# A change to a kernel

A Trainium2 kernel in raw Bass. Each change is traced through the code before it is run; then its result is given, and at the end why.

## The inputs

From the reference program:

~~~python
kernel_name = 'mk_audio_tower_d1_tok_audfeat4096_r4_b67b80'
~~~

The reference program's inputs, by name, type and shape:

~~~text
x: float32 [32, 256, 256]
L0_tok_W_proj: float32 [1024, 1024]
L0_tok_b_proj: float32 [1024]
L0_tok_ln_g: float32 [1024]
L0_tok_ln_b: float32 [1024]
L0_tok_W_wgen: float32 [1024, 40]
L0_tok_b_wgen: float32 [40]
L0_tok_W_ff: float32 [1024, 1024]
L0_tok_b_ff: float32 [1024]
L0_attn_w_qkv: float32 [1536, 1024]
L0_attn_b_qkv: float32 [1536]
L0_attn_w_o: float32 [1024, 512]
L0_attn_b_o: float32 [1024]
L0_ffn_up: float32 [16, 64, 256]
L0_ffn_down: float32 [16, 256, 64]
L0_ffn_perm: int32 [1024]
~~~

## The kernel

This version passes the check below. Parts that the changes do not touch are left out, as marked.

~~~python
import concourse.bass as bass
from concourse import mybir
from contextlib import ExitStack
BATCH, FRAMES, CHANNELS, STRIDE = 32, 256, 256, 4
SEQ = FRAMES // STRIDE
D = CHANNELS * STRIDE
TOKENS = BATCH * SEQ
P = 128
KB = D // P
N = 512
CH = TOKENS // N
TILES = N // P
TAPS, CONV_HEADS = 5, 8
LOGITS = TAPS * CONV_HEADS
PART = 512
HEAD = 64
PAIRS = PART // P
# ... lines 18 to 21 left out
B_PROJ, LN_G, LN_B, B_FF, B_O, B_Q, B_K, B_V, B_GEN = 0, 8, 16, 24, 32, 40, 44, 48, 52
VECS = 53
UNITS = TILES * CONV_HEADS
ROW = P + TAPS - 1
BAND = SEQ * (ROW + 1) + SEQ
def audio_tower(nc, x_t, w_proj, w_ff, w_gen, w_qkv_t, w_o_t, up, down, vecs, perm, *outs):
# ... lines 28 to 34 left out
    band_s = nc.dram_tensor("band_s", [CH, UNITS * BAND], F32, kind="Internal").ap()
    ctx = ExitStack()
    with ctx:
        base = (nc.sbuf_base + 63) // 64 * 64
        def place(name, shape, dt, at):
            return nc.alloc_sbuf_tensor_at(name, shape, dt, offset=base + at)
        def sem(name):
            return ctx.enter_context(nc.semaphore(name))
        KIB = 1024
        R1, R2, CONST = 0, 64 * KIB, 128 * KIB
        STAGE = CONST + 7 * KIB
        LNT = STAGE + 8 * KIB
        E = LNT + 10 * KIB
        ident = place("ident", [P, P], F32, CONST)
        fold = place("fold", [P, LOGITS], F32, CONST + 1792)
        mean_w = place("mean_w", [P, P], F32, CONST + 512)
# ... lines 51 to 65 left out
        stage = place("stage", [P, 4, N], F32, STAGE)
        wg_raw = place("wg_raw", [P, KB, LOGITS], F32, LNT + 6 * KIB)
        wgs = place("wgs", [P, KB, LOGITS], F32, LNT + 8 * KIB)
        c_bc = place("c_bc", [P, LOGITS], F32, CONST + 6688)
        ccol = place("ccol", [P, 1], F32, CONST + 6848)
        diagc = place("diagc", [P, LOGITS], F32, CONST + 6880)
        acc = place("acc", [P, N], F32, LNT)
# ... lines 73 to 78 stand in the diff
        xa_l = place("xa_l", [P, KB, N], F32R, E + 16 * KIB)
        xs = place("xs", [P, KB, N], F32, R2)
        ho = place("ho", [P, KB, N], F32, R2 + 16 * KIB)
        zero = place("zero", [P, UNITS * BAND // P], F32, R2 + 48 * KIB)
        mean_t = place("mean_t", [P, N], F32, E + 52 * KIB)
        db0 = place("db0", [P, KB, N], F32, R2 + 32 * KIB)
# ... lines 85 to 87 left out
        db_late = place("db_late", [P, KB, N], F32, R1)
# ... lines 89 to 93 left out
        ar = place("ar", [P, 2, N // 2], F32, E + 8 * KIB)
# ... lines 95 to 101 left out
        fo = [place(f"fo{i}", [P, N], F32, at)
              for i, at in enumerate((E + 50 * KIB, E + 52 * KIB, LNT + 2 * KIB, LNT + 4 * KIB))]
        sq0 = place("sq0", [P, 2, N], F32, E + 32 * KIB)
        dc = place("dc", [P, KB, N], F32, R1 + 16 * KIB)
# ... lines 106 to 115 stand in the diff
        pr = place("pr", [P, 2, N // 2], F32, E + 40 * KIB)
        pt = place("pt", [P, 2, N // 2], F32, E + 44 * KIB)
# ... lines 118 to 123 stand in the diff
        vs0 = place("vs0", [P, PAIRS, N], F32, LNT)
        h2 = [place(f"h2_{i}", [P, KB, N], F32, E + 32 * i * KIB) for i in range(2)]
        up_f = place("up_f", [P, KB, FF_MID], F32, R1)
        dn_f = place("dn_f", [P, KB * FFB, FF_IN], F32, R1 + 32 * KIB)
        gt = [place(f"gt{i}", [P, FFB, N], F32, at) for i, at in enumerate((R2, R1 + 40 * KIB))]
# ... lines 129 to 131 left out
        dd = place("dd", [P, KB, N], F32, R2 + 48 * KIB)
        mtd = [place(f"mtd{i}", [P, N], F32, at) for i, at in enumerate((E + 48 * KIB, R2 + 8 * KIB))]
        rtd = [place(f"rtd{i}", [P, N], F32, at) for i, at in enumerate((E + 50 * KIB, R2 + 10 * KIB))]
        bank = [ctx.enter_context(nc.psum_tensor(f"bank{i}", [P, N], F32)) for i in range(8)]
# ... lines 136 to 154 stand in the diff
        sm5, exp5, skewed = (sem(s) for s in ("sm5", "exp5", "skewed"))
        band_ld = [[sem(f"band_ld{n}{i}") for i in range(2)] for n in range(2)]
        yt_mm, at_mm, yt_ev, ar_ev = (
            sem(s) for s in ("yt_mm", "at_mm", "yt_ev", "ar_ev"))
        cv_mm, cv_hi, cv_lo, ff_mm, ff_ev, ff_add = (
            sem(s) for s in ("cv_mm", "cv_hi", "cv_lo", "ff_mm", "ff_ev", "ff_add"))
        res_ld = [sem(f"res_ld{i}") for i in range(2)]
        fo_st = [sem(f"fo_st{i}") for i in range(4)]
        c_ld, xc_sc, xc_hi, xc_lo, xc_used = (sem(s) for s in ("c_ld", "xc_sc", "xc_hi", "xc_lo", "xc_used"))
        v_mm, v_ev, qk_mm, q_ev, k_ev = (
            sem(s) for s in ("v_mm", "v_ev", "qk_mm", "q_ev", "k_ev"))
        s_mm, s_masked, s_max, s_sub, s_exp, s_sum, s_rec, s_norm = (
            sem(s) for s in ("s_mm", "s_masked", "s_max", "s_sub", "s_exp", "s_sum", "s_rec", "s_norm"))
        pt_mm, pt_ev, pv_mm, vo_ev, vo_st = (
            sem(s) for s in ("pt_mm", "pt_ev", "pv_mm", "vo_ev", "vo_st"))
        vs_ld, vs_hi, vs_lo, vs_used, o_mm, o_ev = (
            sem(s) for s in ("vs_ld", "vs_hi", "vs_lo", "vs_used", "o_mm", "o_ev"))
        o_ld = [[sem(f"o_ld{i}{g}") for g in range(2)] for i in range(2)]
# ... lines 173 to 193 left out
        def weight_units():
            units = []
            for half in range(2):
                for k in range(KB):
                    cols = slice(half * N, half * N + N)
                    units.append((w_proj[k * P:(k + 1) * P, cols], wp_h[:, k, cols], wp_l[:, k, cols], "v"))
            for half in range(2):
                for k in range(KB):
# ... lines 202 to 216 stand in the diff
        lo_before = [[sum(1 for u in units[:n] if u[3] == who) for n in range(len(units) + 1)] for who in "vg"]
        def one_seq(x, s):
            return x.rearrange("p (t s q) -> p s t q", s=2, q=SEQ)[:, s]
        def cv_out(n, h, s):
            return bank[cv_banks(n, h)[s]][:, 0:N // 2].rearrange("p (t q) -> p t q", q=SEQ)
        def wait_units(e, upto):
            if lo_before[0][upto]:
# ... lines 224 to 246 stand in the diff
        def split3(pe, o, w_hl, x_hl, start, stop):
            (wh, wl), (xh, xl) = w_hl, x_hl
# ... lines 249 to 251 left out
        def ln_sum_pool(g, L, blk):
            g.tensor_tensor(acc[:, :], blk(0), blk(1), ALU.add).then_inc(ln_sum, 1)
            for k in range(2, KB):
                since(g, ln_sum, L, 7, k - 1)
                g.tensor_tensor(acc[:, :], acc[:, :], blk(k), ALU.add).then_inc(ln_sum, 1)
        def ln_mean_pe(pe, L):
            since(pe, ln_sum, L, 7, 7)
            since(pe, ln_std, L - 1, 1, 1)
            pe.matmul(bank[LN_BANK][:, :], mean_w[:, :], acc[:, :], start=True, stop=True).then_inc(ln_mean, 1)
        def ln_center_dve(v, L, k, src, dst):
            if k == 0:
                since(v, ln_mean, L, 1, 1)
            v.tensor_tensor(dst, src, bank[LN_BANK][:, :], ALU.subtract).then_inc(ln_d, 1)
        def ln_square_act(act, L, k, d):
            since(act, ln_d, L, 8, k + 1)
            if k >= 2:
                since(act, ln_vac, L, 7, max(1, k - 2))
            act.activation(squares(L)[:, k % 2, :], d, ACT.Square).then_inc(ln_sq, 1)
        def squares(L):
            return sq0 if isinstance(L, int) and L in (CH - 1, CH) else sq
        def ln_var_add(g, L, k):
            since(g, ln_sq, L, 8, k + 1)
            if k > 1:
                since(g, ln_vac, L, 7, k - 1)
            t, at = (sq8, k) if L >= 3 * CH - 2 else (squares(L), k % 2)
            g.tensor_tensor(vacc[:, :], t[:, 0, :] if k == 1 else vacc[:, :], t[:, at, :],
                            ALU.add).then_inc(ln_vac, 1)
        def ln_var_pool(g, L):
            for k in range(1, KB):
                ln_var_add(g, L, k)
# ... lines 282 to 293 left out
        def stat_sum_pool(g, L, k, blk):
            if k > 1:
                since(g, ln_sum, L, 7, k - 1)
            g.tensor_tensor(acc[:, :], blk(0) if k == 1 else acc[:, :], blk(k), ALU.add).then_inc(ln_sum, 1)
        def stat_copy_act(act, L, S):
# ... lines 299 to 301 left out
            act.activation(mean_t[:, :], bank[LN_BANK][:, :], ACT.Copy).then_inc(st_copied, 1)
        def stat_center(e, L, S, k, src):
# ... lines 304 to 307 left out
            elif L < 3 * CH - 2 and k >= 2:
                since(e, ln_vac, L, 7, max(1, k - 2))
            dst = sq8[:, k, :] if L >= 3 * CH - 2 else sq[:, k % 2, :]
            e.tensor_tensor(dst, src, mean_t[:, :], ALU.subtract).then_inc(ln_d, 1)
        def stat_square_act(act, L, k):
# ... lines 313 to 321 stand in the diff
            for t in range(TILES):
                if L < CH:
                    tokens = vacc[:, t * P:(t + 1) * P]
                else:
                    tokens = vacc[:, :].rearrange("q (p t) -> q t p", t=TILES)[:, t, :]
                mm = pe.matmul(bank[b][:, t:t + 1], tokens, mean_w[:, 0:1],
                               start=True, stop=True)
            mm.then_inc(ln_var, 1)
        def stat_std_act(act, L, b=LN_BANK):
# ... lines 331 to 334 left out
            act.activation(rstd4[:, :], bank[b][:, 0:TILES], ACT.Sqrt, bias=eps[:, 0:1]).then_inc(ln_std, 1)
# ... lines 336 to 340 left out
        def _(sp):
# ... lines 342 to 346 left out
                    sp.dma_start(rows[:, :], perm).then_inc(const_ld, 16)
            for k in range(KB):
# ... lines 349 to 355 stand in the diff
            def a_load(c):
                for k in range(KB):
                    sp.wait_ge(a_lo, (c - 1) * KB + k + 1)
                    sp.dma_start(xs[:, k, :], x_t[k * P:(k + 1) * P, c * N:(c + 1) * N]).then_inc(a_ld[k], 16)
            def stat_store(S, i):
                if i == 0:
                    sp.wait_ge(st_copied, S + 1)
                    sp.dma_start(stat_s[S, 0:1, :], mean_t[0:1, :]).then_inc(mean_st, 16)
                else:
                    sp.wait_ge(ln_rstd, S + 1 if S < CH - 1 else S + CH + 2)
                    if S < CH - 1:
                        sp.dma_start(stat_s[S, 1].rearrange("(t p) -> p t", p=P), rstd4[:, :],
                                     allow_slow_non_contiguous=True).then_inc(rstd_st, 16)
                    else:
                        sp.dma_start(stat_s[S, 1].rearrange("(p t) -> p t", t=TILES), rstd4[:, :]).then_inc(rstd_st, 16)
            def a_store(c, g):
                sp.wait_ge(a_ev, c * KB + 4 * g + 4)
                sp.dma_start(h0_s[c, :, g * 4 * N:(g + 1) * 4 * N],
                             ho[:, 4 * g:4 * g + 4, :]).then_inc(a_st[g], 16)
# ... lines 375 to 381 stand in the diff
                sp.dma_start(db[n][:, :, :], h0_s[n]).then_inc(b_ld[n], 16)
                if n < CH - 1:
                    sp.wait_ge(mean_st, 16 * (n + 1))
                    sp.wait_ge(rstd_st, 16 * (n + 1))
                    if n > 0:
                        sp.wait_ge(y_scaled, KB * n)
                    sp.dma_start(mt[:, :], stat_s[n, 0].partition_broadcast(P)).then_inc(b_ld[n], 16)
# ... lines 389 to 407 stand in the diff
                dst = band0 if n == 0 else band
                for i in range(2):
                    part = slice(i * UNITS // 4, (i + 1) * UNITS // 4)
                    for a in range(2):
                        sp.dma_start(dst[a * SEQ:(a + 1) * SEQ, part, :], src[a][:, part, :])\
                          .then_inc(band_ld[n % 2][i], 16)
            for c in range(CH):
                if c + 1 < CH:
                    a_load(c + 1)
# ... lines 417 to 435 stand in the diff
                if 8 * c + m >= 2:
                    sp.wait_ge(ff_add, 8 * c + m - 1)
# ... lines 438 to 449 left out
            for c in range(CH):
                if c == 1:
                    b_load(2)
                    band_load(2)
                if c == 2:
                    band_skew(3)
# ... lines 456 to 475 stand in the diff
                elif c == 1:
                    sp.wait_ge(qk_mm, 8 * CH)
# ... lines 478 to 481 left out
            def h2_load(c):
                if c == 0:
                    sp.wait_ge(qk_mm, 8 * CH)
                elif c == 1:
                    sp.wait_ge(pv_mm, PAIRS * CH)
                else:
                    sp.wait_ge(ln_d, 8 * (2 * CH + c - 1))
# ... lines 489 to 494 left out
                sp.wait_ge(vo_ev, 8 * c + 2 * m + 2)
                sp.dma_start(vals_s[c, :, m * N:(m + 1) * N], vo[:, :]).then_inc(vo_st, 16)
# ... lines 497 to 503 stand in the diff
                        c_load(c + 2)
# ... lines 505 to 511 stand in the diff
            h2_load(1)
            for i in range(4):
# ... lines 514 to 519 left out
            def d_stat_load(n):
                sp.wait_ge(mean_st, 16 * (CH + n))
                sp.wait_ge(rstd_st, 16 * (CH + n))
# ... lines 523 to 552 left out
        def _(g):
# ... lines 554 to 572 left out
            g.memset(zero[:, :], 0.0).then_inc(zero_ok, 1)
            def a_sum(c, ks):
                for k in ks:
                    since(g, a_ev, c, 8, k + 1)
                    stat_sum_pool(g, c, k, lambda i: ho[:, i, :])
            g.wait_ge(masks_ok, 15)
# ... lines 579 to 584 stand in the diff
            def b_add(c, m):
                since(g, ff_ev, c, 8, m + 1)
                since(g, res_ld[m % 2], c, 64, 16 * (m // 2 + 1))
                g.tensor_tensor(fo[m % 4][:, :], fo[m % 4][:, :], res[:, m % 2, :], ALU.add).then_inc(ff_add, 1)
            def c_sum(n):
                since(g, c_ld, n, 16, 16)
# ... lines 591 to 598 stand in the diff
            for m in range(6):
                b_add(CH - 2, m)
            c_sum(0)
            for m in range(6, KB):
                b_add(CH - 2, m)
# ... lines 604 to 664 left out
        def _(act):
# ... lines 666 to 707 left out
            def y_base(n, k):
                since(act, y_scaled, n, 8, k + 1)
                act.activation(db[n][:, k, :], db[n][:, k, :], ACT.Identity,
                               bias=vec[:, LN_B + k:LN_B + k + 1]).then_inc(y_b, 1)
# ... lines 712 to 748 left out
            for u in range(U_FF, U_FF + 4):
                unit_hi(act, u)
            for h in range(CONV_HEADS + 1):
                if h < CONV_HEADS:
# ... lines 753 to 764 stand in the diff
                    last = lambda e: None
# ... lines 766 to 768 left out
            def xc_high(n, k):
                since(act, xc_sc, n, 8, k + 1)
                released(act, n - 1, k, KB, xc_used, qk_mm)
                act.activation(xc_h[:, k, :], dc[:, k, :], ACT.Copy).then_inc(xc_hi, 1)
# ... lines 773 to 778 stand in the diff
                    act.wait_ge(mean_st, 16 * (CH - 1))
# ... lines 780 to 788 left out
                if not ahead:
                    c_squares(0)
# ... lines 791 to 804 stand in the diff
                    c_std(0)
                    for k in range(KB):
# ... lines 807 to 812 stand in the diff
                    if h == CONV_HEADS:
# ... lines 814 to 819 stand in the diff
            b_step(CH - 1, False)
# ... lines 821 to 829 left out
            def c_pt(c, m, b=PT_BANK):
                since(act, pt_mm, c, PAIRS, m + 1)
                since(act, pv_mm, c, PAIRS, m)
                act.activation(pt[:, :, :], bank[b][:, :].rearrange("p (j n) -> p j n", j=2), ACT.Copy).then_inc(pt_ev, 1)
            def c_vals(c, m, banks=PV_BANK):
                since(act, pv_mm, c, PAIRS, m + 1)
                since(act, vo_st, c, 64, 16 * m)
                for s in range(2):
# ... lines 838 to 844 stand in the diff
                    since(act, v_mm, c, 4, t + 1)
                    since(act, pv_mm, c - 1, PAIRS, PAIRS)
                    act.activation(vv[:, t, :], bank[t][:, :], ACT.Copy).then_inc(v_ev, 1)
            def vs_high(c, ks):
                for k in ks:
                    since(act, vs_ld, c, 16, 16)
                    released(act, c - 1, k, PAIRS, vs_used, o_mm)
# ... lines 852 to 863 stand in the diff
                if ahead and later:
                    c_squares(c + 1)
# ... lines 866 to 872 stand in the diff
                        unit_hi(act, u)
                    vs_high(0, range(PAIRS))
                if ahead:
# ... lines 876 to 930 left out
        def _(v):
# ... lines 932 to 1023 left out
                        a_low(c + 1, k)
            y_prep(0)
# ... lines 1026 to 1032 stand in the diff
                    ins = v.tensor_tensor(one_seq(cv_l[:, h, :], s), cv_out(n, h, s),
                                          one_seq(cv_h[:, h, :].bitcast(F32), s), ALU.subtract)
                ins.then_inc(cv_lo, 1)
            for h in range(CONV_HEADS + 1):
                if h < CONV_HEADS:
# ... lines 1038 to 1056 stand in the diff
                    for k in range(KB):
                        v.tensor_tensor(db_late[:, k, :], db_late[:, k, :], rstd[:, :], ALU.mult).then_inc(xh_sc, 1)
                        if k > 0:
                            y_low(CH - 1, k - 1, db_late)
                    y_low(CH - 1, KB - 1, db_late)
# ... lines 1062 to 1078 left out
            def xc_low(n, k):
                since(v, xc_hi, n, 8, k + 1)
                since(v, xc_sc, n, 8, k + 1)
                v.tensor_tensor(xc_l[:, k, :], dc[:, k, :], xc_h[:, k, :].bitcast(F32),
                                ALU.subtract).then_inc(xc_lo, 1)
# ... lines 1084 to 1125 left out
            def o_low(c, ks):
                for k in ks:
                    since(v, vs_hi, c, 4, k + 1)
                    src = vs0 if c == 0 else vs
                    v.tensor_tensor(vs_l[:, k, :], src[:, k, :], vs_h[:, k, :].bitcast(F32),
                                    ALU.subtract).then_inc(vs_lo, 1)
            def c_step(c, ahead):
                later = not (isinstance(c, int) and c == 0)
# ... lines 1134 to 1143 left out
                else:
                    o_low(0, range(PAIRS))
                c_qk(c, 2)
# ... lines 1147 to 1155 stand in the diff
                    c_qk(c + 1, 0)
            chunks(v, 0, CH - 1, lambda c: c_step(c, True))
            c_step(CH - 1, False)
            def o_evac(c, ms):
                for m in ms:
                    v.wait_ge(o_ld[c % 2][m // 4], 16 * (c // 2 + 1))
                    v.wait_ge(o_mm, 8 * c + m + 1)
                    v.scalar_tensor_tensor(out=h2[c % 2][:, m, :], in0=bank[m][:, :],
                                           scalar=vec[:, B_O + m:B_O + m + 1], in1=h2[c % 2][:, m, :],
                                           op0=ALU.add, op1=ALU.add).then_inc(o_ev, 1)
            def o_sum(c):
                for m in range(SUM_SPLIT, KB):
                    v.wait_ge(o_ev, 8 * c + m + 1)
                    v.wait_ge(ln_sum, 7 * (2 * CH + c) + m - 1)
                    v.tensor_tensor(acc[:, :], acc[:, :], h2[c % 2][:, m, :], ALU.add).then_inc(ln_sum, 1)
# ... lines 1171 to 1222 left out
        def _(pe):
            def a_group(c, g, k):
# ... lines 1225 to 1234 left out
                for m in ms:
                    cols = slice(m * P, (m + 1) * P)
                    mm = split3(pe, bank[m][:, :], (wp_h[:, k, cols], wp_l[:, k, cols]),
# ... lines 1238 to 1242 left out
            def gate_weights():
# ... lines 1244 to 1247 left out
                for k in range(KB):
                    mm = pe.matmul(bank[7][0:LOGITS, 64:65], wg_raw[:, k, :], vec[:, LN_B + k:LN_B + k + 1],
# ... lines 1250 to 1276 left out
            def gate_block(n, k):
                since(pe, yr_lo, n, 8, k + 1)
                if k == 0 and n < CH - 1:
                    pe.wait_ge(a_ev, 8 * (n + 1))
                if k == 0 and n == CH - 1:
                    pe.wait_ge(ff_ev, 8)
                for whole in (True, False) if k == 0 else (False, True):
                    if whole:
                        mm = pe.matmul(bank[7][0:2 * LOGITS, :], wg[:, k, :, :], yr_h[:, k % 2, :],
                                       start=k == 0, stop=k == KB - 1)
                    else:
                        mm = pe.matmul(bank[7][0:LOGITS, :], wg[:, k, 0, :], yr_l[:, k % 2, :],
                                       start=False, stop=False)
                mm.then_inc(yr_used, 1)
            def gate_turn(n):
                since(pe, lg_ev, n, 1, 1)
                for t in range(TILES):
                    mm = pe.matmul(bank[7][:, t * LOGITS:(t + 1) * LOGITS],
# ... lines 1295 to 1305 stand in the diff
                    pe.wait_ge(yt_ev, 8 * n + h - 1)
                y, b = db[n], band0 if n == 0 else band
                for t in range(TILES):
                    mm = pe.transpose(bank[YT_BANKS[h % 2]][:, t * P:(t + 1) * P], y[:, h, t * P:(t + 1) * P],
                                      ident[:, :])
# ... lines 1311 to 1326 stand in the diff
                else:
                    pe.wait_ge(cv_lo, 8 * n + h)
                since(pe, yt_ev, n, 8, h + 1)
                since(pe, ar_ev, n, 8, h + 1)
                halves = [slice(SEQ * i, SEQ * i + SEQ) for i in range(2)]
                for t in range(TILES):
                    for f in range(2):
                        col = t * P + f * SEQ
                        for s in range(2):
                            mm = pe.matmul(bank[cv_banks(n, h)[s]][halves[f], t * SEQ:(t + 1) * SEQ],
                                           yt[halves[s], h % 2, col:col + SEQ],
                                           ar[halves[s], h % 2, t * SEQ:(t + 1) * SEQ], start=True, stop=True)
                mm.then_inc(cv_mm, 1)
            def ff_group(c, g, k):
# ... lines 1341 to 1343 left out
                if isinstance(c, int) and c == 0 and g < 2:
                    wait_units(pe, U_FF + KB * g + k + 1)
                for m in ms:
                    cols = slice(m * P, (m + 1) * P)
                    mm = split3(pe, bank[m][:, :], (wf_h[:, k, cols], wf_l[:, k, cols]),
# ... lines 1349 to 1359 stand in the diff
                    if not ahead and i == 1:
                        pe.wait_ge(ff_ev, 8 * (CH - 1))
                        ln_mean_pe(pe, CH)
                    if not ahead and i == 9:
                        ln_var_pe(pe, CH)
                    ff_group(c, i // KB, i % KB)
                    if c == 1 and 0 <= i - 5 < KB:
                        gate_block(LATE, i - 5)
                    if c == 1 and i == 14:
# ... lines 1369 to 1377 stand in the diff
                    pe.wait_ge(ff_ev, 8 * c)
                else:
# ... lines 1380 to 1388 left out
            turn(0, 0)
            for h in range(CONV_HEADS):
# ... lines 1391 to 1402 stand in the diff
                else:
                    since(pe, q_ev, c, 4, 1)
                    since(pe, k_ev, c, 4, 1)
                for k in range(KB):
                    since(pe, xc_lo, c, 8, k + 1)
                    if isinstance(c, int) and c == 0:
                        wait_units(pe, U_V + k + 1)
                    if beside and k == 4:
                        beside()
                    for t in ts:
                        cols = slice(t * P, (t + 1) * P)
                        mm = split3(pe, bank[t][:, :], (xc_h[:, k, cols], xc_l[:, k, cols]),
                                    (wv_h[:, k, :], wv_l[:, k, :]), k == 0, k == KB - 1)
                        if k == KB - 1:
# ... lines 1417 to 1422 stand in the diff
                    since(pe, q_ev, c - 1, 4, 4)
                    since(pe, k_ev, c - 1, 4, 4)
                cols = slice(m * P, (m + 1) * P)
                for k in range(KB):
                    if m == 0:
                        since(pe, xc_lo, c, 8, k + 1)
                        if first:
                            wait_units(pe, U_QK + 2 * k + 2)
                    for i, (wh, wl) in enumerate(((wq_h, wq_l), (wk_h, wk_l))):
                        mm = split3(pe, bank[i][:, :], (wh[:, k, cols], wl[:, k, cols]),
                                    (xc_h[:, k, :], xc_l[:, k, :]), k == 0, k == KB - 1)
                        if k == KB - 1:
                            mm.then_inc(qk_mm, 1)
                    if m == PAIRS - 1 and k < KB - 1:
                        mm.then_inc(xc_used, 1)
                    if beside and k == 3:
                        beside()
            def c_scores(c, m):
# ... lines 1441 to 1444 left out
                for u in range(TILES // 2):
                    for s in range(2):
                        for i in range(2):
                            at = (2 * u + i) * P + s * SEQ
                            for j in range(2):
                                mm = pe.matmul(bank[4 + j][halves[i], u * P + s * SEQ:u * P + (s + 1) * SEQ],
# ... lines 1451 to 1454 left out
            def c_turn(c, m, b=PT_BANK):
                for j in range(2):
# ... lines 1457 to 1461 left out
                    for u in range(TILES // 2):
                        at = j * N // 2 + u * P
                        mm = pe.transpose(bank[b][:, at:at + P], pr[:, j, u * P:(u + 1) * P], ident[:, :])
                mm.then_inc(pt_mm, 1)
            def c_mix(c, m, banks=PV_BANK):
# ... lines 1467 to 1470 left out
                for t in range(TILES):
                    for j in range(2):
                        col = m * P + j * HEAD
                        for s in range(2):
                            mm = pe.matmul(bank[banks[s]][halves[j], t * SEQ:(t + 1) * SEQ],
# ... lines 1476 to 1478 left out
            def c_step(c, ahead):
                later = not (isinstance(c, int) and c == 0)
# ... lines 1481 to 1547 left out
            def ff_up(c, a, blk):
# ... lines 1549 to 1551 left out
                cols = slice(blk * P, (blk + 1) * P)
                halves = [slice(FF_IN * j, FF_IN * (j + 1)) for j in range(2)]
                for j, r in enumerate(halves):
                    mm = pe.matmul(bank[2 * blk + j][:, :], up_f[r, a, cols], dd[r, a, :], start=True, stop=True)
# ... lines 1556 to 1570 left out
            for s in range(CH * KB):
# ... lines 1572 to 1578 left out
                    if s == VAR_AT[i]:
                        stat_var_pe(pe, 3 * CH - 2 + i, 2 * CH - 3 + i, FF_VAR_BANK)
# ... lines 1581 to 1587 stand in the diff
VAR_BANK = 3
# ... lines 1589 to 1594 stand in the diff
def kernel(**inputs):
    import numpy as np
# ... lines 1597 to 1599 left out
    def cols(v):
# ... lines 1601 to 1617 left out
    for name, v in arrays.items():
        v = np.ascontiguousarray(v)
        given[name] = v
        args.append(nc.dram_tensor(name, v.shape, mybir.dt.from_np(v.dtype), kind="ExternalInput").ap())
    for c in range(CH):
        args.append(nc.dram_tensor(f"out_{c}", (D, N), mybir.dt.float32, kind="ExternalOutput").ap())
# ... lines 1624 to 1627 left out
~~~

## The check

Each version is built for the chip and then run in the instruction-level simulator with its race detector on. The run must end, and the outputs must be finite and agree with the reference within bounds. A version can fail by a data race, a semaphore race, a deadlock, NaN or inf, wrong values, a read of memory that it has not written, or a refusal by the build. The simulator fills memory that was never written with NaN and refuses most reads of bytes that still belong to an earlier tile. The race detector takes semaphore waits and drains, with what follows from them, as order. Queue order serves between TensorE's matmuls and transposes, except in the row-tile case below; on another engine it does not order a compute instruction's write after an earlier compute instruction's read, whatever the distance. It also counts as data races, when nothing orders them, two engines on one PSUM bank and 32-partition quadrant, reads included; two matmuls from different row tiles of one tiling mode into one bank and quadrant; and two Pool instructions in which different Q7 cores both read or both write the same 16 partitions, the cores being counted from each operand's start partition. A wait on an engine's compute instruction covers its earlier compute instructions. Most reads of SBUF or PSUM bytes last written under another tensor's name are refused, padding included.

## Change 1, to the kernel above

~~~diff
--- before.py
+++ after.py
@@ -73,6 +73,7 @@
         sq = place("sq", [P, 2, N], F32, LNT + 2 * KIB)
         vacc = place("vacc", [P, N], F32, LNT + 6 * KIB)
         rstd = place("rstd", [P, N], F32, LNT + 8 * KIB)
+        mean3 = place("mean3", [P, N], F32, LNT + 8 * KIB)
         wp_h = place("wp_h", [P, KB, D], F32R, R1)
         wp_l = place("wp_l", [P, KB, D], F32R, R1 + 32 * KIB)
         xa_h = place("xa_h", [P, KB, N], F32R, E)
@@ -106,10 +107,13 @@
         vv = place("vv", [P, TILES, PART], F32, R1)
         wk_h = place("wk_h", [P, KB, PART], F32R, R1 + 32 * KIB)
         wk_l = place("wk_l", [P, KB, PART], F32R, R1 + 48 * KIB)
-        wv_h = place("wv_h", [P, KB, PART], F32R, R2)
-        wv_l = place("wv_l", [P, KB, PART], F32R, R2 + 16 * KIB)
-        wq_h = place("wq_h", [P, KB, PART], F32R, R2 + 32 * KIB)
-        wq_l = place("wq_l", [P, KB, PART], F32R, R2 + 48 * KIB)
+        wk_r = place("wk_r", [P, KB, PART], F32, R1 + 48 * KIB)
+        wv_l = place("wv_l", [P, KB, PART], F32R, R2)
+        wv_r = place("wv_r", [P, KB, PART], F32, R2)
+        wv_h = place("wv_h", [P, KB, PART], F32R, R2 + 16 * KIB)
+        wq_l = place("wq_l", [P, KB, PART], F32R, R2 + 32 * KIB)
+        wq_r = place("wq_r", [P, KB, PART], F32, R2 + 32 * KIB)
+        wq_h = place("wq_h", [P, KB, PART], F32R, R2 + 48 * KIB)
         xc_h = place("xc_h", [P, KB, N], F32R, E)
         xc_l = place("xc_l", [P, KB, N], F32R, E + 16 * KIB)
         qk = place("qk", [P, 2, N], F32, E + 32 * KIB)
@@ -118,6 +122,7 @@
         vo = place("vo", [P, N], F32, E + 52 * KIB)
         wo_h = place("wo_h", [P, PAIRS, D], F32R, R2)
         wo_l = place("wo_l", [P, PAIRS, D], F32R, R2 + 16 * KIB)
+        wo_r = place("wo_r", [P, PAIRS, D], F32, R2 + 16 * KIB)
         vs_h = place("vs_h", [P, PAIRS, N], F32R, R1 + 16 * KIB)
         vs_l = place("vs_l", [P, PAIRS, N], F32R, R1 + 24 * KIB)
         vs = place("vs", [P, PAIRS, N], F32, E + 16 * KIB)
@@ -136,19 +141,20 @@
         LN_BANK = 6
         const_ld = sem("const_ld")
         masks_ok = sem("masks_ok")
-        stage_ld = [sem(f"stage_ld{i}") for i in range(4)]
+        w_ld = [sem(f"w_ld{i}") for i in range(RAW)]
+        ff_used = sem("ff_used")
         w_hi = sem("w_hi")
         w_lo_v = sem("w_lo_v")
         w_lo_g = sem("w_lo_g")
         wg_ok = sem("wg_ok")
         wg_mm, wg_cent, wg_hi, wg_lo = sem("wg_mm"), sem("wg_cent"), sem("wg_hi"), sem("wg_lo")
-        zero_ok, band_zeroed = sem("zero_ok"), [sem(f"band_zeroed{c}") for c in range(CH)]
+        zero_ok, band_zeroed = sem("zero_ok"), sem("band_zeroed")
         a_ld = [sem(f"a_ld{k}") for k in range(KB)]
         a_hi, a_lo, a_used, a_mm, a_ev = (sem(s) for s in ("a_hi", "a_lo", "a_used", "a_mm", "a_ev"))
         a_st = [sem(f"a_st{g}") for g in range(2)]
         ln_sum, ln_vac, ln_mean, ln_d, ln_sq, ln_var, ln_std, ln_rstd = (
             sem(s) for s in ("ln_sum", "ln_vac", "ln_mean", "ln_d", "ln_sq", "ln_var", "ln_std", "ln_rstd"))
-        st_copied, mean_st, rstd_st = sem("st_copied"), sem("mean_st"), sem("rstd_st")
+        st_copied, mean_st, rstd_st, mean3_ok = sem("st_copied"), sem("mean_st"), sem("rstd_st"), sem("mean3_ok")
         b_ld, y_cent = [sem(f"b_ld{n}") for n in range(CH)], sem("y_cent")
         xh_sc, y_scaled, y_b, yr_hi, yr_lo, yr_used, lg_ev, lgt_mm = (
             sem(s) for s in ("xh_sc", "y_scaled", "y_b", "yr_hi", "yr_lo", "yr_used", "lg_ev", "lgt_mm"))
@@ -202,15 +208,18 @@
                     cols = slice(half * N, half * N + N)
                     units.append((w_ff[k * P:(k + 1) * P, cols], wf_h[:, k, cols], wf_l[:, k, cols], "g"))
             for k in range(KB):
-                units.append((w_qkv_t[k * P:(k + 1) * P, 2 * PART:3 * PART], wv_h[:, k, :], wv_l[:, k, :], "v"))
+                units.append((w_qkv_t[k * P:(k + 1) * P, 2 * PART:3 * PART], wv_h[:, k, :], wv_l[:, k, :], "v",
+                              wv_r[:, k, :], k // 2 + 1))
             for k in range(KB):
-                for col, h, l, who in ((0, wq_h, wq_l, "g" if k < 4 else "v"), (1, wk_h, wk_l, "v")):
+                for col, h, l, who, r, dead in ((0, wq_h, wq_l, "g" if k < 4 else "v", wq_r, k // 2 + 1),
+                                                (1, wk_h, wk_l, "v", wk_r, k + 1)):
                     units.append((w_qkv_t[k * P:(k + 1) * P, col * PART:(col + 1) * PART],
-                                  h[:, k, :], l[:, k, :], who))
+                                  h[:, k, :], l[:, k, :], who, r[:, k, :], dead))
             for half in range(2):
                 for k in range(PAIRS):
                     cols = slice(half * N, half * N + N)
-                    units.append((w_o_t[k * P:(k + 1) * P, cols], wo_h[:, k, cols], wo_l[:, k, cols], "g"))
+                    units.append((w_o_t[k * P:(k + 1) * P, cols], wo_h[:, k, cols], wo_l[:, k, cols], "g",
+                                  wo_r[:, k, cols], None))
             return units
         units = weight_units()
         U_PROJ, U_FF, U_V, U_QK, U_O, U_END = 0, 16, 32, 40, 56, 64
@@ -224,23 +233,42 @@
                 e.wait_ge(w_lo_v, lo_before[0][upto])
             if lo_before[1][upto]:
                 e.wait_ge(w_lo_g, lo_before[1][upto])
+        def raw_load(e, u):
+            src, _, _, _, raw, dead = units[u]
+            if dead is None:
+                e.wait_ge(v_mm, 4 * CH)
+            elif dead == KB:
+                e.wait_ge(ff_mm, 8 * CH)
+            else:
+                e.wait_ge(ff_used, dead)
+            if u - RAW >= U_V:
+                who = 0 if units[u - RAW][3] == "v" else 1
+                e.wait_ge((w_lo_v, w_lo_g)[who], lo_before[who][u - RAW + 1])
+            e.dma_start(raw, src).then_inc(w_ld[(u - U_V) % RAW], 16)
+        def unit_landed(e, u):
+            if u >= U_V:
+                i = (u - U_V) % RAW
+                e.wait_ge(w_ld[i], 16 * ((u - U_V) // RAW + 1 + (U_V // 4 if i < 4 else 0)))
+            else:
+                e.wait_ge(w_ld[u % 4], slot_count(u))
         def unit_load(e, u):
             if u >= 4:
                 who = 0 if units[u - 4][3] == "v" else 1
                 e.wait_ge((w_lo_v, w_lo_g)[who], lo_before[who][u - 3])
             src = units[u][0]
-            e.dma_start(stage[:, u % 4, :], src).then_inc(stage_ld[u % 4], 16)
+            e.dma_start(stage[:, u % 4, :], src).then_inc(w_ld[u % 4], 16)
         def slot_count(u):
             return 16 * (u // 4 + 1)
         def unit_views(u):
-            return stage[:, u % 4, :], units[u][1], units[u][2]
+            raw = units[u][4] if u >= U_V else stage[:, u % 4, :]
+            return raw, units[u][1], units[u][2]
         def unit_hi(act, u):
-            act.wait_ge(stage_ld[u % 4], slot_count(u))
+            unit_landed(act, u)
             st, h, _ = unit_views(u)
             act.activation(h, st, ACT.Copy).then_inc(w_hi, 1)
         def unit_lo(e, u):
             e.wait_ge(w_hi, u + 1)
-            e.wait_ge(stage_ld[u % 4], slot_count(u))
+            unit_landed(e, u)
             st, h, l = unit_views(u)
             e.tensor_tensor(l, st, h.bitcast(F32), ALU.subtract)\
              .then_inc(w_lo_v if units[u][3] == "v" else w_lo_g, 1)
@@ -313,9 +341,9 @@
             since(act, ln_d, L, 8, k + 1)
             d = sq8[:, k, :] if L >= 3 * CH - 2 else sq[:, k % 2, :]
             act.activation(d, d, ACT.Square).then_inc(ln_sq, 1)
-        def stat_mean_pe(pe, L):
+        def stat_mean_pe(pe, L, b=LN_BANK):
             since(pe, ln_sum, L, 7, 7)
-            pe.matmul(bank[LN_BANK][:, :], mean_w[:, :], acc[:, :], start=True, stop=True).then_inc(ln_mean, 1)
+            pe.matmul(bank[b][:, :], mean_w[:, :], acc[:, :], start=True, stop=True).then_inc(ln_mean, 1)
         def stat_var_pe(pe, L, S, b=LN_BANK):
             since(pe, ln_vac, L, 7, 7)
             since(pe, st_copied, S, 1, 1)
@@ -349,7 +377,7 @@
                 unit_load(sp, U_PROJ + KB + k)
             def band_zero(c):
                 sp.wait_ge(zero_ok, 1)
-                sp.dma_start(band_s[c].rearrange("(p n) -> p n", p=P), zero[:, :]).then_inc(band_zeroed[c], 16)
+                sp.dma_start(band_s[c].rearrange("(p n) -> p n", p=P), zero[:, :]).then_inc(band_zeroed, 16)
             band_zero(0)
             for u in range(U_FF, U_FF + 4):
                 unit_load(sp, u)
@@ -375,7 +403,7 @@
             def b_load(n):
                 for g in range(2):
                     sp.wait_ge(a_st[g], 16 * (n + 1))
-                if n in (1, 3):
+                if n == 1:
                     sp.wait_ge(a_mm, CH * KB)
                 elif n == 2:
                     sp.wait_ge(yt_mm, KB * n)
@@ -389,19 +417,16 @@
                     sp.dma_start(rt[:, :], stat_s[n, 1].partition_broadcast(P)).then_inc(b_ld[n], 16)
             def band_skew(n):
                 sp.wait_ge(sm5, n * 8 + 8)
-                sp.wait_ge(band_zeroed[n], 16)
+                sp.wait_ge(band_zeroed, 16 * min(n + 2, CH))
                 for s in range(2):
                     dst = band_s[n].rearrange("(u n) -> u n", u=UNITS)[:, s * SEQ:s * SEQ + SEQ * (ROW + 1)]
                     dst = dst.rearrange("u (q n) -> q u n", q=SEQ)[:, :, 0:TAPS]
                     sp.dma_start(dst, wk5[s * SEQ:(s + 1) * SEQ, :, :]).then_inc(skewed, 16)
             def band_load(n):
                 sp.wait_ge(skewed, 32 * (n + 1))
-                if n == 0:
-                    for c in range(CH):
-                        sp.wait_ge(band_zeroed[c], 16)
-                elif n == 1:
+                if n == 1:
                     sp.wait_ge(a_mm, CH * KB)
-                else:
+                elif n > 1:
                     sp.wait_ge(at_mm, n * KB)
                 src = band_s[n].rearrange("(u n) -> u n", u=UNITS)[:, TAPS - 1:TAPS - 1 + SEQ * ROW]
                 src = src.rearrange("(m a) (q n) -> a q m n", a=2, q=SEQ)[:, :, :, 0:P]
@@ -417,19 +442,17 @@
                     band_zero(c + 1)
                 if c == CH - 1:
                     b_load(0)
+                    band_load(0)
                 if c > 0:
                     stat_store(c - 1, 0)
                     stat_store(c - 1, 1)
                     band_skew(c - 1)
-                if c == CH - 1:
-                    band_load(0)
                 a_store(c, 0)
                 a_store(c, 1)
             b_load(1)
             band_load(1)
             for u in range(U_FF + 4, U_FF + 12):
                 unit_load(sp, u)
-            b_load(3)
             for u in range(U_FF + 12, U_V):
                 unit_load(sp, u)
             def res_load(c, m):
@@ -456,20 +479,18 @@
                     band_load(3)
                 res_load(c, 0)
                 res_load(c, 1)
-                if c == CH - 1:
-                    for u in range(U_V, U_V + 4):
-                        unit_load(sp, u)
                 for m in range(KB):
+                    if c == CH - 1:
+                        for u in {4: range(U_V, U_QK), 6: range(U_QK, U_QK + 2), 7: range(U_QK + 2, U_QK + 4)}.get(m, ()):
+                            raw_load(sp, u)
                     ff_store(c, m)
                     if m == 5 and c == CH - 2:
                         c_load(0)
                     if m + 2 < KB:
                         res_load(c, m + 2)
-            for u in range(U_V + 4, U_QK + 8):
-                unit_load(sp, u)
+            for u in range(U_QK + 4, U_O):
+                raw_load(sp, u)
             c_load(1)
-            for u in range(U_QK + 8, U_O):
-                unit_load(sp, u)
             def vs_load(c):
                 if c == 0:
                     sp.wait_ge(xc_sc, 8 * CH)
@@ -497,7 +518,7 @@
             for c in range(CH):
                 if c + 1 == CH:
                     for u in range(U_O, U_O + 4):
-                        unit_load(sp, u)
+                        raw_load(sp, u)
                     vs_load(0)
                 for m in range(PAIRS):
                     if m == PAIRS - 1 and c + 2 < CH:
@@ -505,7 +526,7 @@
                     vo_store(c, m)
                     if c + 1 == CH and m == 0:
                         for u in range(U_O + 4, U_END):
-                            unit_load(sp, u)
+                            raw_load(sp, u)
                     if c + 1 == CH and m == 1:
                             h2_load(0)
             vs_load(1)
@@ -579,6 +600,7 @@
             for c in range(CH - 1):
                 a_sum(c, range(1, KB))
                 ln_var_pool(g, c)
+            a_sum(CH - 1, range(1, KB))
             g.wait_ge(at_mm, 8)
             for u in range(U_FF, U_V):
                 unit_lo(g, u)
@@ -591,8 +613,13 @@
                 ln_sum_pool(g, n + CH, lambda k: dc[:, k, :])
             for m in range(3):
                 b_add(0, m)
-            ln_var_pool(g, CH - 1)
-            for m in range(3, KB):
+            for k in range(1, 4):
+                ln_var_add(g, CH - 1, k)
+            for m in range(3, 6):
+                b_add(0, m)
+            for k in range(4, KB):
+                ln_var_add(g, CH - 1, k)
+            for m in range(6, KB):
                 b_add(0, m)
             for m in range(KB):
                 b_add(1, m)
@@ -753,12 +780,16 @@
                     turn_evac(0, h)
                 if h > 0:
                     conv_high(0, h - 1)
+                if h == MEAN_AFTER + 2:
+                    act.wait_ge(ln_mean, CH)
+                    act.activation(mean3[:, :], bank[MEAN_BANK][:, :], ACT.Copy).then_inc(mean3_ok, 1)
             for i in range(2):
                 act.wait_ge(a_st[i], 16 * CH)
             for u in range(U_FF + 4, U_FF + 8):
+                act.wait_ge(ln_d, 8 * (CH - 1) + u - U_FF - 3)
                 unit_hi(act, u)
-            def c_squares(n):
-                for k in range(KB):
+            def c_squares(n, ks=range(KB)):
+                for k in ks:
                     ln_square_act(act, n + CH, k, dc[:, k, :])
             def c_std(n):
                 if isinstance(n, int) and n == 0:
@@ -773,6 +804,7 @@
             def b_step(c, ahead):
                 first = c == 0
                 if first:
+                    act.wait_ge(ln_d, 8 * CH)
                     for k in range(KB):
                         y_base(1, k)
                         unit_hi(act, U_FF + 8 + k)
@@ -791,14 +823,11 @@
                 ff_relu(c, 0)
                 ff_relu(c, 1)
                 ff_relu(c, 2)
-                if first:
-                    for k in range(KB):
-                        ln_square_act(act, CH - 1, k, db_late[:, k, :])
                 if c == 1:
-                    for k in range(4):
-                        y_base(2, k)
+                    y_base(2, 0)
+                    y_base(2, 1)
                     gate_logits(CH - 1)
-                    for k in range(4, KB):
+                    for k in range(2, KB):
                         y_base(2, k)
                     gate_exp(CH - 1)
                 if not ahead:
@@ -807,6 +836,10 @@
                         xc_high(0, k)
                 for m in range(3, 6):
                     ff_relu(c, m)
+                if not ahead:
+                    for k in range(4):
+                        act.wait_ge(ff_used, 4 + k // 2 + 1)
+                        unit_hi(act, U_V + k)
                 for h in range(CONV_HEADS + 1):
                     if ahead and h < CONV_HEADS:
                         turn_evac(c + 1, h)
@@ -814,6 +847,8 @@
                         ff_relu(c, 6)
                     if ahead and h > 0:
                         conv_high(c + 1, h - 1)
+                    if first and h < CONV_HEADS:
+                        ln_square_act(act, CH - 1, h, db_late[:, LATE_ORDER[h], :])
                 ff_relu(c, 7)
             for c in range(CH - 1):
                 b_step(c, True)
@@ -838,7 +873,7 @@
                     act.activation(one_seq(vo[:, :], s),
                                    bank[banks[s]][:, 0:N // 2].rearrange("p (t q) -> p t q", q=SEQ), ACT.Identity,
                                    bias=vec[:, B_V + m:B_V + m + 1]).then_inc(vo_ev, 1)
-            for u in range(U_V, U_V + 16):
+            for u in range(U_V + 4, U_O):
                 unit_hi(act, u)
             def c_values(c, ts):
                 for t in ts:
@@ -852,12 +887,12 @@
                     src = vs0 if c == 0 else vs
                     act.activation(vs_h[:, k, :], src[:, k, :], ACT.Copy).then_inc(vs_hi, 1)
             c_values(0, range(TILES))
-            for u in range(U_V + 16, U_O):
-                unit_hi(act, u)
             c_qk(0, 0)
             def c_step(c, ahead):
                 later = not (isinstance(c, int) and c == 0)
                 c_softmax_exp(c, 0)
+                if ahead and not later:
+                    c_squares(c + 1, range(5))
                 if later:
                     c_vals(c - 1, PAIRS - 1)
                     c_values(c, range(TILES))
@@ -866,7 +901,7 @@
                 c_qk(c, 1)
                 c_pt(c, 0)
                 if ahead and not later:
-                    c_squares(c + 1)
+                    c_squares(c + 1, range(5, KB))
                 c_softmax_exp(c, 1)
                 if not ahead:
                     for u in range(U_O, U_O + 4):
@@ -1026,7 +1061,7 @@
             def band_evac(n, h):
                 since(v, at_mm, n, 8, h + 1)
                 since(v, cv_mm, n, 8, h - 1)
-                v.tensor_copy(ar[:, h % 2, :], bank[AT_BANKS[h % 2]][:, 0:N // 2]).then_inc(ar_ev, 1)
+                v.tensor_copy(ar[:, h % 2, :], bank[AT_BANK][:, 0:N // 2]).then_inc(ar_ev, 1)
             def conv_low(n, h):
                 for s in range(2):
                     v.wait_ge(cv_hi, 16 * n + 2 * h + s + 1)
@@ -1038,19 +1073,13 @@
                     band_evac(0, h)
                 if h > 0:
                     conv_low(0, h - 1)
-            def late_sum():
-                v.wait_ge(b_ld[CH - 1], 16)
-                for k in range(1, KB):
-                    if k > 1:
-                        v.wait_ge(ln_sum, 7 * (CH - 1) + k - 1)
-                    v.tensor_tensor(acc[:, :], db_late[:, 0, :] if k == 1 else acc[:, :], db_late[:, k, :],
-                                    ALU.add).then_inc(ln_sum, 1)
             def b_step(c):
                 if c == 0:
+                    v.wait_ge(mean3_ok, 1)
+                    v.wait_ge(a_mm, 8 * CH)
+                    for k in LATE_ORDER:
+                        v.tensor_tensor(db_late[:, k, :], ho[:, k, :], mean3[:, :], ALU.subtract).then_inc(ln_d, 1)
                     y_prep(1)
-                    late_sum()
-                    for k in range(KB):
-                        ln_center_dve(v, CH - 1, k, db_late[:, k, :], db_late[:, k, :])
                 if c == 1:
                     ln_rstd_dve(v, CH - 1)
                     v.wait_ge(ln_sq, 8 * CH)
@@ -1147,9 +1176,12 @@
                 c_softmax_in(c, 2)
                 c_softmax_out(c, 2)
                 if ahead:
-                    for k in range(KB):
+                    for k in range(LOW_FIRST):
                         xc_low(c + 1, k)
                 c_qk(c, 3)
+                if ahead:
+                    for k in range(LOW_FIRST, KB):
+                        xc_low(c + 1, k)
                 c_softmax_in(c, 3)
                 c_softmax_out(c, 3)
                 if ahead:
@@ -1295,11 +1327,10 @@
                                    lg[:, t * P:(t + 1) * P], fold[0:2 * LOGITS, :], start=True, stop=True)
                 mm.then_inc(lgt_mm, 1)
             def turn(n, h):
-                if h == 0:
-                    pe.wait_ge(y_b, 8 * n + 8)
+                pe.wait_ge(y_b, 8 * n + h + 1)
                 if h < 2:
                     if n == 0:
-                        pe.wait_ge(a_ev, 8 * CH)
+                        pe.wait_ge(a_ev, 8 * (CH - 1) + YT_BANKS[1] + 1)
                     else:
                         pe.wait_ge(ff_ev, 8 * (n - 1) + YT_BANKS[h] + 1)
                 else:
@@ -1311,16 +1342,17 @@
                 mm.then_inc(yt_mm, 1)
                 if h % 4 == 0:
                     pe.wait_ge(band_ld[n % 2][h // 4], 32 * (n // 2 + 1))
-                if h >= 2:
-                    pe.wait_ge(ar_ev, 8 * n + h - 1)
+                if h >= 1:
+                    pe.wait_ge(ar_ev, 8 * n + h)
                 elif n > 0:
-                    pe.wait_ge(ff_ev, 8 * (n - 1) + AT_BANKS[h] + 1)
+                    pe.wait_ge(ff_ev, 8 * (n - 1) + AT_BANK + 1)
                 for u in range(TILES // 2):
-                    mm = pe.transpose(bank[AT_BANKS[h % 2]][:, u * P:(u + 1) * P], b[:, h * TILES // 2 + u, :],
+                    mm = pe.transpose(bank[AT_BANK][:, u * P:(u + 1) * P], b[:, h * TILES // 2 + u, :],
                                       ident[:, :])
                 mm.then_inc(at_mm, 1)
             def conv(n, h):
                 if n == 0:
+                    pe.wait_ge(a_ev, 8 * (CH - 1) + cv_banks(n, h)[1] + 1 + (h == 0))
                     since(pe, cv_lo, n, 8, h - 1)
                 elif h == 0:
                     pe.wait_ge(ff_ev, 8 * (n - 1) + CV_BANKS[0][1] + 1)
@@ -1349,11 +1381,13 @@
                                 (cv_h[:, k, :], cv_l[:, k, :]), k == 0, k == KB - 1)
                     if k == KB - 1:
                         mm.then_inc(ff_mm, 1)
+                if g == 2 and c == CH - 1 and k < KB - 1:
+                    mm.then_inc(ff_used, 1)
             def b_step(c, ahead):
                 LATE = CH - 1
                 for i in range(2 * KB):
-                    if c == 0 and i == 12:
-                        ln_mean_pe(pe, LATE)
+                    if c == 0 and i == KB:
+                        pe.wait_ge(mean3_ok, 1)
                     if c == 1 and i == 1:
                         pe.wait_ge(ff_ev, 8)
                         ln_var_pe(pe, LATE)
@@ -1369,9 +1403,7 @@
                         gate_turn(LATE)
                 if ahead:
                     turn(c + 1, 0)
-                if c == 0:
-                    pe.wait_ge(ln_d, 8 * CH)
-                elif c == 1:
+                if c == 1:
                     pe.wait_ge(ln_std, CH)
                     pe.wait_ge(sm5, 8 * LATE + 1)
                 elif ahead:
@@ -1391,12 +1423,14 @@
                 if h + 1 < CONV_HEADS:
                     turn(0, h + 1)
                 conv(0, h)
+                if h == MEAN_AFTER:
+                    stat_mean_pe(pe, CH - 1, MEAN_BANK)
             for c in range(CH - 1):
                 b_step(c, True)
             b_step(CH - 1, False)
             def c_values(c, ts, beside=None):
-                if isinstance(c, int) and c == 0:
-                    pe.wait_ge(ff_ev, 8 * CH)
+                if c == 0:
+                    pe.wait_ge(ff_ev, 8 * (CH - 1) + TILES)
                 elif 2 in ts:
                     since(pe, pt_ev, c - 1, 4, 4)
                     since(pe, vo_ev, c - 1, 8, 8)
@@ -1417,6 +1451,8 @@
                             mm.then_inc(v_mm, 1)
             def c_qk(c, m, beside=None):
                 first = isinstance(c, int) and c == 0
+                if m == 0 and first:
+                    pe.wait_ge(ff_ev, 8 * CH)
                 if m == 1 or (m == 0 and first):
                     since(pe, v_ev, c, 4, 2)
                 elif m == 0:
@@ -1581,7 +1617,9 @@
                 if s == VAR_AT[0]:
                     stat_mean_pe(pe, 3 * CH - 1)
 A_GROUPS = [(0, 1, 2), (3, 4, 5), (6, 7)]
-YT_BANKS, AT_BANKS, CV_BANKS = (0, 2), (1, 5), ((3, 4), (6, 7))
+YT_BANKS, AT_BANK, CV_BANKS = (0, 2), 1, ((3, 4), (6, 7))
+MEAN_AFTER, MEAN_BANK = 3, 5
+LATE_ORDER = (0, 2, 4, 6, 1, 3, 5, 7)
 PT_BANK, PT_LAST = 2, 6
 PV_BANK, PV_LAST = (7, 3), (7, 0)
 SUM_SPLIT = 5
@@ -1589,6 +1627,8 @@
 CENTERS = ({0: (0, 1), 1: (2, 3), 2: (4, 5), 3: (6, 7)},
            {8: (0, 1), 9: (2, 3), 10: (4, 5), 11: (6, 7)})
 VAR_AT, FF_VAR_BANK = (6, 14), 7
+RAW = 9
+LOW_FIRST = 6
 PREP_AFTER, GATHER_AFTER = 4, 5
 def cv_banks(n, h):
     return CV_BANKS[h % 2 if n == 0 else 0]
~~~

### Trace

**1. The diff in order.**
- Places: `mean3` shares `rstd`'s bytes (LNT+8K). `wk_r`, `wv_r`, `wq_r` and `wo_r` are raw views over `wk_l`, `wv_l`, `wq_l` and `wo_l`. The high and low halves of wv and wq swap.
- Semaphores: `stage_ld` (4) becomes `w_ld` (9). `ff_used` and `mean3_ok` are new. `band_zeroed` goes from four semaphores to one.
- Units 32 to 63 load straight into raw views by `raw_load`. `unit_landed` replaces the stage waits.
- `stat_mean_pe` takes a bank.
- SP: `band_zero`'s increment and the `band_skew` and `band_load` waits change, `b_load(3)` goes, and `raw_load` calls sit in the store loop.
- Pool: `a_sum(CH-1)` is added and the variance adds are interleaved.
- ACT: copy to `mean3`, `ln_d` waits, early `unit_hi`, moved squares.
- DVE: `late_sum` goes, and centering reads `ho` in `LATE_ORDER`. `xc_low` is split.
- PE: `AT_BANK` = 1, new `a_ev` and `ff_ev` waits, the mean in bank 5, `ff_used` increments.

**2. `w_ld` counts.** TOKENS = 2048, so CH = 4. Units 0 to 31 give each of `w_ld[0..3]` eight increments, 128 in all. Unit 32 waits for 16*(0+1+8) = 144 on `w_ld[0]`. Unit 36 waits for 16 on `w_ld[4]`. Unit 41 waits for 16*(1+1+8) = 160 on `w_ld[0]`. Can two loads on one semaphore be in flight together? `raw_load` of u ≥ 41 first waits for the low half of u-9, which itself waited for that load. Units 32 to 35 wait on `ff_used`, after PE has used all the FF units. The counts agree.

**3. Raw destinations.** `wv_r[:, k]` lies at R2+2k KiB, under FF weight row k//2 if the hidden `wf` tensors take 4 KiB a row from R2. The load waits for `ff_used` ≥ k//2+1. `ff_used` counts g == 2, k = 0..6 in the last chunk, after groups 0 and 1. `wv_h[:, k]` for k = 0..3 lies 16 KiB higher, under rows 4 and 5, and ACT waits for `4 + k // 2 + 1`, that is 5, 5, 6, 6. The `wk_r` waits reach 7, then `ff_mm` 32 for k = 7. `wo_r` overlies `wv_h` and waits for `v_mm` 16. The low halves are subtracted in place, elementwise, and read later under their own name. The placements of `wf` and `cv` are left out, yet the numbers fit them.

**4. Does SP block itself?** At m = 4 it waits for `ff_used` 1..4 before store 4. Group 2 needs banks 6 and 7 and `cv_lo`, not that store. ACT's relu 6 needs store 2, which precedes. At m = 6, unit 41 waits for the low half of unit 32, whose load went out at m = 4. The DVE lines in between are left out, but no printed wait closes a cycle.

**5. `mean3`.** Pool's `a_sum(3)` brings `ln_sum` to 28. PE writes bank 5 after `conv(0,3)`, and `a_ev` = 32 is implied by that sum, so bank 5 has been evacuated. ACT copies at h = 5. PE waits for `mean3_ok` at i = 8, before group 1 touches bank 5. DVE waits for `mean3_ok` before reading. `rstd` is first written over `mean3` in `ln_std_act` for chunk 3, after the variance chain, which rests on all eight `ln_d`. The bytes are ordered.

**6. `ho` against the FF weights.** Unit U_FF+4 writes row 4, first half, at R2+16K, which is `ho` block 0. It waits for `ln_d` ≥ 25, the first of `LATE_ORDER`. Units +5 to +7 hit blocks 2, 4 and 6 and wait for 26 to 28. The second halves hit 1, 3, 5 and 7 behind `ln_d` ≥ 32. `db_late` overlies `wp_h`, and `a_mm` ≥ 32 covers PE's reads of it.

**7. Turns and squares.** `turn(0,0)` waits for `a_ev` 24+2+1 = 27, covering banks 0, 1 and 2. `conv(0,0)` waits for 30 (banks 3, 4) and `conv(0,1)` for 32 (banks 6, 7). The single AT bank waits for `ar_ev` 8n+h. Square 6 needs `ln_vac` at 4 within the chunk, which Pool gives after `b_add(0, 5)`, and relu 5 precedes it on ACT. There is no cycle.

**8. `band_zeroed`.** All four zeroing DMAs now increment one semaphore: `sp.dma_start(band_s[c]..., zero[:, :]).then_inc(band_zeroed, 16)`. SP's issue order:
- before the loop: zero(0);
- c = 0: `a_load(1)`, `band_zero(1)`;
- c = 1: `a_load(2)`, `band_zero(2)`, stat stores, then `band_skew(0)`.

`band_skew(0)` waits for 16*min(0+2, 4) = 32. Three DMAs, 48 increments, have been issued. Is zero(2) held back until zero(0) and zero(1) land? The waits between are `a_lo` in `a_load(2)`, and `a_ev` in the stores of chunk 0. None rests on a zeroing DMA's completion. No hidden line can index `band_zeroed[c]` now that it is a single semaphore, and the printed waiter is `band_skew` alone.

**9. Does queue order help?** The Trainium skill's page on DMA bandwidth and descriptors says that a DMA counts its semaphore up engine by engine, that completion is not FIFO per issuing engine, and that two DMAs in flight on one semaphore can satisfy a wait before the earlier has fully landed. So 32 may come from zero(1) and zero(2), or from parts of all three. The wait then does not prove that zero(0) has finished, and the skew writes `band_s[0]`, the same DRAM. At c = 2, `band_skew(1)` waits for 48 with 64 issued, the same shape. Only n = 2 and n = 3 wait for everything issued.

**10. Comparison with other shared semaphores.** `a_st`, for instance, appears serialised through reuse of its source buffer. `zero` is never rewritten between the zeroing DMAs, so it gives no such chain. The earlier four semaphores had supplied the distinction.

**11. Weighing.** The weight, mean and bank changes close as far as printed. The open place is `band_skew(0)`: a wait for 32 that increments from three unordered DMAs can meet. A write-write race on `band_s[0]` follows from the same gap, but the ambiguous wait comes first. Forecast: a semaphore race.

Verdict before the run: it fails with a semaphore race (chance of passing: 17 in 100).

### Result

The version failed with a data race.

~~~text
RaceCondition: Single-core race (core 0)
WRITE(band0_87) without proper synchronization with prior op READ(zero_84) that updates band_zeroed to 64, but this WRITE only waited on band_zeroed >= 48. Both are SDMA packets (numbered per (queue, engine) ring, over the whole run, in the order their producers registered them): prior is packets on HWDGE queue of SP (qSPDynamicHW) engines 0,1,2,3,4,5,6,7,8,9,10,11,12,13,14,15 (#65 on engine 0); current is packets on HWDGE queue of SP (qSPDynamicHW) engines 0,1,2,3,4,5,6,7,8,9,10,11,12,13,14,15 (#75 on engine 0): the two DMAs spray these bytes over their engines differently (or the simulator d [cut]
Prior Instruction I-267 :  SP DMACopy wait:S[zero_ok]>=1 out=[dt.float32@band_s_set+823296:[[2144, 128], [1, 2144]]] in=[dt.float32@zero_84_set:[[2144, 128], [1, 2144]]] queue=qSPDynamicHW mode=Copy oob_is_err=True cce_op=AluOpType.bypass single_packet=False ant_dge_precooked=True  update:S[band_zeroed]+=16
Current Instruction I-288 :  SP DMACopy wait:S[skewed]>=32 out=[dt.float32@band0_87_set:[[2048, 64], [128, 8], [1, 128]]] in=[dt.float32@band_s_set+4:[[132, 64], [17152, 8], [1, 128]]] queue=qSPDynamicHW mode=Copy oob_is_err=True cce_op=AluOpType.bypass single_packet=False ant_dge_precooked=False  update:S[band_ld00]+=16
~~~

## Trying a fix

The message sets the `band0` write of `band_load(0)` against the `zero` read of the fourth zeroing DMA, whose increment brings `band_zeroed` to 64. The write is covered only by a wait for 48. The message is cut after its remark on engine spread. SP issues `band_zero(3)` at c = 2, then `band_skew(1)`, which waits for 16*min(3, 4) = 48. At c = 3 the change runs `band_load(0)` before `band_skew(2)`, the first wait for 64, and drops its wait for all zeroing. A repair needs 64 before that load. `min(n + 3, CH)` gives 48, 64, 64, 64, all that has been issued at each skew. It also mends the partial waits of steps 8 and 9, which a wait added in `band_load` alone would leave.

~~~diff
--- before.py
+++ after.py
@@ -418,5 +418,5 @@
             def band_skew(n):
                 sp.wait_ge(sm5, n * 8 + 8)
-                sp.wait_ge(band_zeroed, 16 * min(n + 2, CH))
+                sp.wait_ge(band_zeroed, 16 * min(n + 3, CH))
                 for s in range(2):
                     dst = band_s[n].rearrange("(u n) -> u n", u=UNITS)[:, s * SEQ:s * SEQ + SEQ * (ROW + 1)]
~~~

`band_skew(1)` now waits for 64 on SP before `band_load(0)` is issued, so every read of `zero` is over when `band0` is written. Every skew count equals what SP has already issued, and those DMAs need only `zero_ok`, so no deadlock should follow. The remaining risk is a second fault that this race hid, in the moved weights, the bank 5 mean or the left-out placements. The printed waits for those agree, so passing is likely. Chance of passing: 81 in 100.

The patched version passed the check.

The pass confirms that the race on `zero` is gone and that no deadlock or hidden fault shows in the simulator; the patched version was not run on a chip. `min(n + 3, CH)` itself gives 3, 4, 4, 4; 48 and 64 are 16 times that. The patch cures the fault. It gives up letting the first two skews, and SP's later DMAs, go out before the newest zeroing DMA lands.

## Why change 1 failed

Before the change, the loop over `sp.wait_ge(band_zeroed[c], 16)` let all four reads of `zero` finish before `band0` was filled. By the Trainium skill's page on DMA bandwidth and descriptors, nothing orders DMAs across the 16 engines; only the full completion count does. Within one ring a later packet's write does come after an earlier packet's read, but the read of `zero` runs over 128 partitions and the write of `band0` over 64, so the same bytes can fall to different engines, as the message remarks. The place of `band0` is left out; that it shares bytes with `zero` rests on the message. The hazard is therefore real on a chip: `band_zero(3)` could copy band data into `band_s[3]`. The two are issued far apart, and no chip run shows it.

The trace in hindsight. No step visited `band_load`. Step 1 lists its waits as changed. Step 8 then calls `band_skew` the only printed waiter and does not ask what the deleted `for c in range(CH): sp.wait_ge(band_zeroed[c], 16)` had protected. Filling `band0` from `band_s[0]` never needed `band_zeroed[1]` to `[3]`. Those waits could only guard the source `zero`.

Step 10 came close: "`zero` is never rewritten between the zeroing DMAs". It did not ask who overwrites those bytes afterwards.

Steps 8, 9 and 11 built the forecast on `band_skew(0)` waiting for 32 with 48 issued. The count is right, but the failing run went past `band_skew(0)` and `band_skew(1)` to `band_load(0)`, and the checker reported neither a semaphore race nor a race on `band_s[0]`. Step 11's forecast that the ambiguous wait comes first is therefore not borne out. An intermediate count with several DMAs in flight does not by itself say which of them have landed. But step 8's "None rests on a zeroing DMA's completion" overlooks a rule of the skill page: a DMA's increment lands only after every earlier write from that engine. `a_load(1)` is issued behind `band_zero(0)` and, like it, covers 128 partitions and so all 16 engines. `a_load(2)` waits for `a_lo`. If the left-out low halves wait for `a_ld`, as their reads of `xs` need, zero(0) has landed before zero(2) is issued, and in the same way zero(1) before zero(3). The race on `band_s[0]` of steps 9 and 11 is then absent, and what the section on the fix calls mending the partial waits is not needed for the skews' own data. In the patch, the needed part is the 64 that SP waits for before `band_load(0)`.

To carry over. When a change deletes a wait on DMA completions or moves the call that held it, list both sides of each DMA that the wait covered. A wait that the consumer's data does not need may be what frees the DMA's source bytes for a later write.
